# First version of a hand-synchronised causal cross-attention plus routed FFN kernel: five engine programs, SBUF overlays, PSUM bank plan and split-precision matmuls

A Trainium2 kernel in raw Bass, reviewed for correctness before it was run.

## The reference

~~~python
import numpy as np
import jax
import jax.numpy as jnp
def _softmax(x, axis=-1):
    return jax.nn.softmax(x, axis=axis)
def _gelu(x):
    return jax.nn.gelu(x, approximate=True)
def _silu(x):
    return jax.nn.silu(x)
def _sigmoid(x):
    return jax.nn.sigmoid(x)
def _layernorm(x, axis=-1, eps=1e-05):
    m = jnp.mean(x, axis=axis, keepdims=True)
    v = jnp.var(x, axis=axis, keepdims=True)
    return (x - m) / jnp.sqrt(v + eps)
def _scatter_add(tgt, idx, src, axis=0):
    return tgt.at[idx].add(src)
def _segment_sum(src, seg, n):
    return jax.ops.segment_sum(src, seg, n)
kernel_name = 'mk_xattn_ffn_d1_seqx_r4_c583c4'
def setup_inputs(seed: int=0):
    np.random.seed(seed)
    _w = jnp.asarray
    def _rec_inputs():
        import jax
        import jax.numpy as jnp
        _rk = jax.random.key(seed)
        x = -0.0002928 + 1 * jax.random.normal(jax.random.fold_in(_rk, 1), (2, 512, 256), jnp.float32)
        _lenS = 512 - jax.random.randint(jax.random.fold_in(_rk, 7), (2,), 0, max(1, 512 // 4) + 1, jnp.int32)
        _lenS2 = 1024 - jax.random.randint(jax.random.fold_in(_rk, 8), (2,), 0, max(1, 1024 // 4) + 1, jnp.int32)
        _ctx_1024P = jax.random.normal(jax.random.fold_in(_rk, 11), (2, 16, 256), jnp.float32)
        _ctx_1024c = jax.random.dirichlet(jax.random.fold_in(_rk, 511), 0.3 * jnp.ones((16,), jnp.float32), (2, 1024))
        _ctx_1024t = jnp.einsum('bsk,bkd->bsd', _ctx_1024c, _ctx_1024P)
        _ctx_1024t = _ctx_1024t * jax.lax.rsqrt(jnp.mean(jnp.square(_ctx_1024t)) + 1e-12) * 0.953939
        ctx_1024 = -1.39393e-06 + 0.999914 * (_ctx_1024t + 0.3 * jax.random.normal(jax.random.fold_in(_rk, 611), (2, 1024, 256), jnp.float32))
        return (x, ctx_1024)
    x, ctx_1024 = _rec_inputs()
    def _L0_xattn_setup():
        import jax, jax.numpy as jnp
        import numpy as np
        B, S, D, H = (2, 512, 256, 16)
        HD = D // H
        SCALE = HD ** (-0.5)
        NEG = -1000000000.0
        key = jax.random.key(seed)
        ks = jax.random.split(key, 7)
        w_std = 1.0 / np.sqrt(D)
        return {'query': jax.random.normal(ks[0], (B, S, D), dtype=jnp.float32), 'key': jax.random.normal(ks[1], (B, S, D), dtype=jnp.float32), 'value': jax.random.normal(ks[2], (B, S, D), dtype=jnp.float32), 'Wq': jax.random.normal(ks[3], (D, D), dtype=jnp.float32) * w_std, 'Wk': jax.random.normal(ks[4], (D, D), dtype=jnp.float32) * w_std, 'Wv': jax.random.normal(ks[5], (D, D), dtype=jnp.float32) * w_std, 'Wo': jax.random.normal(ks[6], (D, D), dtype=jnp.float32) * w_std}
    _L0_xattn_all = _L0_xattn_setup()
    _L0_xattn_in = {k: v for k, v in _L0_xattn_all.items() if k in ('Wq', 'Wk', 'Wv', 'Wo')}
    del _L0_xattn_all
    def _L0_ffn_setup():
        import jax, jax.numpy as jnp
        import numpy as np
        H = 256
        I = 1024
        E = 4
        LN_EPS = 1e-12
        def _layer_norm(x, gamma, beta, eps=LN_EPS):
            mu = jnp.mean(x, axis=-1, keepdims=True)
            var = jnp.mean(jnp.square(x - mu), axis=-1, keepdims=True)
            return (x - mu) * jax.lax.rsqrt(var + eps) * gamma + beta
        key = jax.random.key(seed)
        ks = jax.random.split(key, 8)
        B, S = (4, 128)
        scale = 0.02
        return {'hidden_states': jax.random.normal(ks[0], (B, S, H), jnp.float32), 'W_router': jax.random.normal(ks[1], (H, E), jnp.float32) * scale, 'W1': jax.random.normal(ks[2], (E, H, I), jnp.float32) * scale, 'b1': jax.random.normal(ks[3], (E, I), jnp.float32) * scale, 'Wo': jax.random.normal(ks[4], (I, H), jnp.float32) * scale, 'bo': jax.random.normal(ks[5], (H,), jnp.float32) * scale, 'ln_gamma': jnp.ones((H,), jnp.float32), 'ln_beta': jnp.zeros((H,), jnp.float32)}
    _L0_ffn_all = _L0_ffn_setup()
    _L0_ffn_in = {k: v for k, v in _L0_ffn_all.items() if k in ('W_router', 'W1', 'b1', 'Wo', 'bo', 'ln_gamma', 'ln_beta')}
    del _L0_ffn_all
    return {'x': x, 'ctx_1024': ctx_1024, 'L0_xattn_Wq': _L0_xattn_in['Wq'], 'L0_xattn_Wk': _L0_xattn_in['Wk'], 'L0_xattn_Wv': _L0_xattn_in['Wv'], 'L0_xattn_Wo': _L0_xattn_in['Wo'], 'L0_ffn_W_router': _L0_ffn_in['W_router'], 'L0_ffn_W1': _L0_ffn_in['W1'], 'L0_ffn_b1': _L0_ffn_in['b1'], 'L0_ffn_Wo': _L0_ffn_in['Wo'], 'L0_ffn_bo': _L0_ffn_in['bo'], 'L0_ffn_ln_gamma': _L0_ffn_in['ln_gamma'], 'L0_ffn_ln_beta': _L0_ffn_in['ln_beta']}
def reference(x, ctx_1024, L0_xattn_Wq, L0_xattn_Wk, L0_xattn_Wv, L0_xattn_Wo, L0_ffn_W_router, L0_ffn_W1, L0_ffn_b1, L0_ffn_Wo, L0_ffn_bo, L0_ffn_ln_gamma, L0_ffn_ln_beta):
    import jax
    import jax.numpy as jnp
    def _L0_xattn_ref(query, key, value, Wq, Wk, Wv, Wo):
        import jax, jax.numpy as jnp
        import numpy as np
        B, S, D, H = (2, 512, 256, 16)
        HD = D // H
        SCALE = HD ** (-0.5)
        NEG = -1000000000.0
        b, sq, d = query.shape
        sk = key.shape[1]
        q = (query @ Wq.T).reshape(b, sq, H, HD).transpose(0, 2, 1, 3)
        k = (key @ Wk.T).reshape(b, sk, H, HD).transpose(0, 2, 1, 3)
        v = (value @ Wv.T).reshape(b, sk, H, HD).transpose(0, 2, 1, 3)
        scores = jnp.einsum('bhqd,bhkd->bhqk', q, k) * SCALE
        causal = jnp.arange(sq)[:, None] >= jnp.arange(sk)[None, :]
        scores = jnp.where(causal[None, None], scores, NEG)
        attn = jax.nn.softmax(scores, axis=-1)
        out = jnp.einsum('bhqk,bhkd->bhqd', attn, v)
        out = out.transpose(0, 2, 1, 3).reshape(b, sq, d)
        return out @ Wo.T
    def _L0_ffn_ref(hidden_states, W_router, W1, b1, Wo, bo, ln_gamma, ln_beta):
        import jax, jax.numpy as jnp
        import numpy as np
        H = 256
        I = 1024
        E = 4
        LN_EPS = 1e-12
        def _layer_norm(x, gamma, beta, eps=LN_EPS):
            mu = jnp.mean(x, axis=-1, keepdims=True)
            var = jnp.mean(jnp.square(x - mu), axis=-1, keepdims=True)
            return (x - mu) * jax.lax.rsqrt(var + eps) * gamma + beta
        B, S, _ = hidden_states.shape
        x = hidden_states.reshape(-1, H)
        logits = x @ W_router
        expert_idx = jnp.argmax(logits, axis=-1)
        h = jnp.einsum('th,ehi->tei', x, W1) + b1
        h = jax.nn.gelu(h, approximate=False)
        onehot = jax.nn.one_hot(expert_idx, E, dtype=x.dtype)
        intermediate = jnp.einsum('te,tei->ti', onehot, h)
        y = intermediate @ Wo + bo + x
        y = _layer_norm(y, ln_gamma, ln_beta)
        return y.reshape(B, S, H)
    x = x + _L0_xattn_ref(_layernorm(x, axis=-1), ctx_1024, ctx_1024, L0_xattn_Wq, L0_xattn_Wk, L0_xattn_Wv, L0_xattn_Wo)
    x = x + _L0_ffn_ref(_layernorm(x, axis=-1), L0_ffn_W_router, L0_ffn_W1, L0_ffn_b1, L0_ffn_Wo, L0_ffn_bo, L0_ffn_ln_gamma, L0_ffn_ln_beta)
    return x
_drawn_inputs = setup_inputs
def setup_inputs(seed=0):
    import zlib
    import numpy as np
    out = dict(_drawn_inputs(seed))
    spreads = {'L0_ffn_ln_gamma': (1.0, 0.2), 'L0_ffn_ln_beta': (0.0, 0.1)}
    factors = {'L0_ffn_b1': 8.0, 'L0_ffn_bo': 5.794}
    for name, (base, spread) in spreads.items():
        noise = np.random.default_rng([zlib.crc32(name.encode()), seed]).standard_normal(out[name].shape)
        drawn = base * np.exp(spread * noise) if base else spread * noise
        out[name] = jnp.asarray(drawn.astype(out[name].dtype))
    for name, factor in factors.items():
        out[name] = (out[name] * factor).astype(out[name].dtype)
    return out
~~~

## The kernel

A first version; none has passed the check yet.

The kernel fuses layernorm, causal cross-attention, residual, a second layernorm and a top-1 routed FFN with its own layernorm, all in raw Bass with explicit semaphores. Queries and keys are cut into three bf16 parts stacked along the contraction, so one bf16 matmul of 96 rows gives near-fp32 scores. Two further rows carry minus the row maximum into the transposed scores, so Exp can run straight from PSUM. The FFN masks its input per expert and uses float32r high and low parts for W1, and late buffers overlay early ones so that everything fits in SBUF.

~~~python
import concourse.bass as bass
from concourse import mybir
from contextlib import ExitStack
def cross_attention_moe_ffn(nc: bass.Bass, x, ctxT, wqT, wkT, wvT, woT, w_router, w1, b1, wo, bo, gamma, beta, out):
    fp32, bf16, f32r = mybir.dt.float32, mybir.dt.bfloat16, mybir.dt.float32r
    ALU, ACT = mybir.AluOpType, mybir.ActivationFunctionType
    P = 128
    B, SQ, D = x.shape
    HD = 16
    H = D // HD
    SCALE = HD ** -0.5
    KC = D // P
    QT = SQ // P
    NT = B * QT
    HU = P // HD
    NU = B * KC
    GH = 4
    NG = B * H // GH
    GB = NG // B
    NH = B * H
    E, _, I = w1.shape
    IC = I // P
    LN_EPS, FFN_EPS = 1e-5, 1e-12
    PARTS_Q = (0, 0, 0, 1, 1, 2)
    PARTS_K = (0, 1, 2, 0, 1, 0)
    KROWS = HD * len(PARTS_Q)
    KROWS_M = KROWS + 2
    PCOLS = P * QT * (QT + 1) // 2
    NEG = -1.0e30
    LAG = 8
    AUG = 3
    PR = 8
    ctx = ExitStack()
    with ctx:
        SBUF_BASE = 16512
        place = {"next": SBUF_BASE}
        def width(shape, dt):
            n = mybir.dt.size(dt)
            for d in shape[1:]:
                n *= d
            return -(-n // 32) * 32
        def sb(name, shape, dt=fp32):
            at = place["next"]
            place["next"] = at + width(shape, dt)
            place[name] = at
            return nc.alloc_sbuf_tensor_at(name, shape, dt, offset=at)
        def over(name, shape, dt, first, skip=0):
            return nc.alloc_sbuf_tensor_at(name, shape, dt, offset=place[first] + skip)
        def sem(name):
            return ctx.enter_context(nc.semaphore(name))
        xs = sb("xs", [P, NT, D])
        xn = sb("xn", [P, NT, D])
        xnT = sb("xnT", [P, KC, B * SQ])
        ctxT_s = sb("ctxT_s", [P, KC, B, SQ])
        w1f = over("w1f", [P, 2, E, KC, P], fp32, "ctxT_s")
        wqkv = sb("wqkv", [P, 3, KC, D])
        g_ring = over("g_ring", [P, 2, SQ], fp32, "wqkv")
        wo_att = sb("wo_att", [P, GB, D])
        vaug = sb("vaug", [P, NT, H, 32])
        aug = sb("aug", [P, AUG, 2, HU, SQ], bf16)
        pT = sb("pT", [P, PR, PCOLS])
        split = sb("split", [P, 2, 3, SQ], bf16)
        rest = sb("rest", [P, 2, SQ])
        oT = sb("oT", [P, 2, SQ])
        rec = over("rec", [P, SQ], fp32, "wqkv", 4 * KC * 2 * D)
        onT = sb("onT", [P, GB, SQ])
        w1h = sb("w1h", [P, 2, E, KC, P], f32r)
        w1l = sb("w1l", [P, 2, E, KC, P], f32r)
        wo_s = sb("wo_s", [P, IC, D])
        wr_s = sb("wr_s", [P, KC, E])
        b1f = sb("b1f", [36, I])
        b1s = over("b1s", [36, I], f32r, "rest")
        gam = sb("gam", [P, D])
        bet = sb("bet", [P, D])
        bo_s = sb("bo_s", [P, D])
        junk = sb("junk", [P, SQ], bf16)
        mask = sb("mask", [P, SQ], bf16)
        ident = sb("ident", [P, P])
        identb = sb("identb", [P, P], bf16)
        ones_sq = sb("ones_sq", [P, P])
        sel = sb("sel", [P, P])
        mhalf = sb("mhalf", [P, QT])
        mmax = sb("mmax", [P, 2, QT, GH])
        mparts = sb("mparts", [P, 2, QT, 2, GH], bf16)
        mrow = sb("mrow", [2 * GH, 2, SQ], bf16)
        stats = sb("stats", [P, 3, NT, 6])
        mv = sb("mv", [P, 3, NT, 2])
        veps = sb("veps", [P, 3, NT])
        rstd = sb("rstd", [P, 3, NT])
        lg = sb("lg", [P, NT, E])
        lmax = sb("lmax", [P, NT])
        pri = sb("pri", [P, E])
        oh = sb("oh", [P, NT, 36])
        ohT = over("ohT", [36, B * SQ], f32r, "split")
        XB = E * KC * SQ * 4
        xmT = [[over(f"xmT{half}{part}", [P, E, KC, SQ], f32r, first, part * XB) for part in range(2)]
               for half, first in enumerate(("aug", "pT"))]
        xm_s = over("xm_s", [P, 2, E * D], fp32, "aug", 2 * XB)
        ps = ctx.enter_context(nc.psum_tensor("ps", [P, 8, 512], fp32))
        S0, T0, PO, PM = 0, 3, 6, 7
        ld_x = [sem(f"ld_x{b}") for b in range(B)]
        ld_ctx = [sem(f"ld_ctx{b}") for b in range(B)]
        ld_wq, ld_wk, ld_wv = sem("ld_wq"), sem("ld_wk"), sem("ld_wv")
        ld_small = sem("ld_small")
        ld_b1 = sem("ld_b1")
        ld_woT = sem("ld_woT")
        ld_wo = sem("ld_wo")
        ld_w1 = [sem("ld_w1a"), sem("ld_w1b")]
        zeroed = sem("zeroed")
        vzero = sem("vzero")
        stat_done = sem("stat_done")
        veps_done = sem("veps_done")
        rstd_done = sem("rstd_done")
        xn_done = sem("xn_done")
        pre_fill = sem("pre_fill")
        pre_act = sem("pre_act")
        pre_dve = sem("pre_dve")
        mid_done = sem("mid_done")
        low_done = sem("low_done")
        scr_done = [sem("scr_done0"), sem("scr_done1")]
        aug_done = [sem(f"aug_done{s}") for s in range(AUG)]
        s_fill = sem("s_fill")
        s_free = sem("s_free")
        m_done = sem("m_done")
        mh_done = sem("mh_done")
        mdma_done = [sem("mdma_done0"), sem("mdma_done1")]
        t_fill = sem("t_fill")
        t_free = sem("t_free")
        p_masked = sem("p_masked")
        pv_done = sem("pv_done")
        o_done = sem("o_done")
        pm_fill = sem("pm_fill")
        pm_free = sem("pm_free")
        on_done = sem("on_done")
        post_fill = sem("post_fill")
        post_act = sem("post_act")
        post_dve = sem("post_dve")
        oh_step = sem("oh_step")
        xm_done = sem("xm_done")
        b1_done = sem("b1_done")
        w1h_done = sem("w1h_done")
        w1l_done = sem("w1l_done")
        h_fill = sem("h_fill")
        g_done = sem("g_done")
        y_done = sem("y_done")
        xb_done = sem("xb_done")
        fin = sem("fin")
        z_done = sem("z_done")
        out_done = sem("out_done")
        scr = nc.dram_tensor("parts_scratch", (2 * NU, P, 3, SQ), bf16, kind="Internal").ap()
        PRE = []
        for b in range(B):
            PRE += [("xT", b * QT + t) for t in range(QT)]
            PRE += [("qk", 2 * (b * KC + c) + j) for c in range(KC) for j in range(2)]
            PRE += [("v", b * QT + t) for t in range(QT)]
        NPRE = len(PRE)
        def dve_jobs(i):
            return sum(k == "qk" for k, _ in PRE[:i])
        OPEN_JOBS = {GH - 1: [("mT", 0)], LAG - 1: [("mT", 1)]}
        STEPS = NH + 3
        STEP_JOBS = {}
        for n in range(STEPS):
            jobs = []
            g = (n + GH) // GH
            if n % GH == 0 and LAG // GH <= g < NG:
                jobs.append(("mT", g))
            if n % GH == 2 and n >= GH + 2:
                jobs.append(("R", (n - 6) // GH))
            if 0 <= n - (GB * GH + 3) < QT:
                jobs.insert(0, ("x1", n - (GB * GH + 3)))
            STEP_JOBS[n] = jobs
        PMJOBS = OPEN_JOBS[GH - 1] + OPEN_JOBS[LAG - 1] + [j for n in range(STEPS) for j in STEP_JOBS[n]]
        PM_AT = {j: i for i, j in enumerate(PMJOBS)}
        POST = [("x1", t) for t in range(QT, NT)]
        for b in range(B):
            POST += [("xT", b * QT + t) for t in range(QT)] + [("logits", b), ("ohT", b)]
            for t in range(b * QT, (b + 1) * QT):
                POST += [("xmA", t), ("xmB", t)]
        POST_AT = {j: i for i, j in enumerate(POST)}
        def post_act_before(i):
            return sum(k in ("xT", "ohT", "xmA", "xmB") for k, _ in POST[:i])
        def post_dve_before(i):
            return sum(k in ("x1", "logits", "xmA", "xmB") for k, _ in POST[:i])
        def ybank(t):
            return ps[:, 3 + t // 2, t % 2 * D:(t % 2 + 1) * D]
        T_COL = {0: 0, 1: 512, 3: 896, 2: 1024}
        T_LEN = {kt: (QT - kt) * P for kt in range(QT)}
        S_COL = {3: 0, 2: 512, 0: 896, 1: 1024}
        S_LEN = {qt: (qt + 1) * P for qt in range(QT)}
        block = ctx.enter_context(nc.Block())
        @block.sync
        def _(sp):
            for b in range(B):
                sp.dma_start(xs[:, b * QT:(b + 1) * QT, :],
                             x[b].rearrange("(t p) d -> p t d", p=P)).then_inc(ld_x[b], 16)
                if b == 0:
                    sp.dma_start(wqkv[:, 0, :, :], wqT.rearrange("(k p) n -> p k n", p=P)).then_inc(ld_wq, 16)
                sp.dma_start(ctxT_s[:, :, b, :], ctxT[b, :, 0:SQ].rearrange("(k p) s -> p k s", p=P)
                             ).then_inc(ld_ctx[b], 16)
                if b == 0:
                    sp.dma_start(wqkv[:, 1, :, :], wkT.rearrange("(k p) n -> p k n", p=P)).then_inc(ld_wk, 16)
                    sp.dma_start(wqkv[:, 2, :, :], wvT.rearrange("(k p) n -> p k n", p=P)).then_inc(ld_wv, 16)
            def stack(u):
                for j in range(2):
                    s = 2 * u + j
                    sp.wait_ge(low_done, s + 1)
                    sp.dma_start(scr[s], split[:, s % 2, :, :]).then_inc(scr_done[s % 2], 16)
                    if u >= AUG and j == 0:
                        sp.wait_ge(t_fill, 2 * HU * (u - AUG + 1))
                    sp.wait_ge(scr_done[s % 2], 16 * (s // 2 + 1))
                    for r, part in enumerate(PARTS_K if j else PARTS_Q):
                        sp.dma_start(aug[r * HD:(r + 1) * HD, u % AUG, j, :, :],
                                     scr[s, :, part, :].rearrange("(h d) t -> d h t", d=HD)
                                     ).then_inc(aug_done[u % AUG], 16)
            def maxima(g):
                u, h0 = g * GH // HU, g * GH % HU
                sp.wait_ge(pm_free, PM_AT[("mT", g)] + 1)
                for part in range(2):
                    sp.dma_start(aug[KROWS + part:KROWS + part + 1, u % AUG, 0, h0:h0 + GH, :],
                                 mrow[part * GH:(part + 1) * GH, g % 2, :]).then_inc(mdma_done[g % 2], 16)
            def load_w1(c):
                if c >= 2:
                    sp.wait_ge(w1l_done, c - 1)
                for e in range(E):
                    sp.dma_start(w1f[:, c % 2, e, :, :], w1[e, :, c * P:(c + 1) * P].rearrange(
                        "(k p) i -> p k i", p=P)).then_inc(ld_w1[c % 2], 16)
            for u in range(AUG):
                stack(u)
                if u == 1:
                    sp.wait_ge(zeroed, 5)
                    for r in range(GH):
                        sp.dma_start(wo_att[32 * r:32 * r + HD, :, :], woT.rearrange(
                            "(g r d) n -> r d g n", r=GH, d=HD)[r]).then_inc(ld_woT, 16)
                    sp.dma_start(wo_s[:], wo.rearrange("(c p) n -> p c n", p=P)).then_inc(ld_wo, 16)
            maxima(0)
            maxima(1)
            sp.wait_ge(pre_act, NPRE)
            load_w1(0)
            load_w1(1)
            maxima(2)
            stack(AUG)
            for g in range(3, NG):
                maxima(g)
            for c in range(2, IC):
                load_w1(c)
            for t in range(NT):
                b = t // QT
                sp.wait_ge(z_done, t + 1)
                sp.dma_start(out[b, (t % QT) * P:(t % QT + 1) * P, :], xn[:, t, :]).then_inc(out_done, 16)
            sp.wait_ge(out_done, 16 * NT)
        @block.gpsimd
        def _(pool):
            nc.gpsimd.memset(ones_sq[:], 1.0).then_inc(veps_done, 1)
            nc.gpsimd.memset(mask[:], 0.0).then_inc(veps_done, 1)
            nc.gpsimd.memset(mhalf[:], -0.5).then_inc(veps_done, 1)
            nc.gpsimd.memset(wo_att[:], 0.0).then_inc(zeroed, 1)
            for e in range(E):
                nc.gpsimd.memset(pri[:, e:e + 1], float(E - e)).then_inc(veps_done, 1)
            pool.wait_ge(veps_done, 7)
            nc.gpsimd.affine_select(out=ident[:], in_=ones_sq[:], compare_op=ALU.is_equal, fill=0.0, base=0,
                                    pattern=[[-1, P]], channel_multiplier=1).then_inc(zeroed, 1)
            nc.gpsimd.affine_select(out=identb[:], in_=ones_sq[:], compare_op=ALU.is_equal, fill=0.0, base=0,
                                    pattern=[[-1, P]], channel_multiplier=1).then_inc(zeroed, 1)
            nc.gpsimd.affine_select(out=mask[:, SQ - P:SQ], in_=mask[:, SQ - P:SQ], compare_op=ALU.is_ge, fill=NEG,
                                    base=0, pattern=[[-1, P]], channel_multiplier=1).then_inc(zeroed, 1)
            nc.gpsimd.affine_select(out=sel[:].rearrange("p (j r) -> p j r", r=32),
                                    in_=ones_sq[:].rearrange("p (j r) -> p j r", r=32),
                                    compare_op=ALU.is_equal, fill=0.0, base=-HD,
                                    pattern=[[-32, GH], [0, 32]], channel_multiplier=1).then_inc(zeroed, 1)
            own = 7
            pool.wait_ge(zeroed, 5)
            pool.dma_start(wr_s[:], w_router.rearrange("(k p) e -> p k e", p=P)).then_inc(ld_small, 16)
            pool.dma_start(gam[:], gamma[None, :].to_broadcast([P, D])).then_inc(ld_small, 16)
            pool.dma_start(bet[:], beta[None, :].to_broadcast([P, D])).then_inc(ld_small, 16)
            pool.dma_start(bo_s[:], bo[None, :].to_broadcast([P, D])).then_inc(ld_small, 16)
            pool.wait_ge(vzero, 4)
            pool.dma_start(b1f[0:E, :], b1).then_inc(ld_b1, 16)
            pool.dma_start(b1f[32:32 + E, :], b1).then_inc(ld_b1, 16)
            def row_scale(which, b, eps, ready):
                nonlocal own
                t = slice(b * QT, (b + 1) * QT)
                pool.wait_ge(stat_done, ready)
                nc.gpsimd.tensor_scalar(veps[:, which, t], mv[:, which, t, 1], eps, None, ALU.add).then_inc(veps_done, 1)
                own += 1
                pool.wait_ge(veps_done, own)
                nc.gpsimd.tensor_tensor(rstd[:, which, t], veps[:, which, t], mhalf[:, 0:QT], ALU.pow
                                        ).then_inc(rstd_done, 1)
            for b in range(B):
                row_scale(0, b, LN_EPS, b + 1)
            for b in range(B):
                for c in range(KC):
                    for j in range(2):
                        s = 2 * (b * KC + c) + j
                        pool.wait_ge(mid_done, s + 1)
                        nc.gpsimd.tensor_tensor(split[:, s % 2, 2, :], rest[:, s % 2, :], split[:, s % 2, 1, :],
                                                ALU.subtract).then_inc(low_done, 1)
            for n in range(NH):
                pool.wait_ge(t_free, 2 * n + 2)
                pt = pT[:, n % PR, :]
                three = pt.rearrange("p (a b) -> p a b", b=2 * P)[:, 0:5:2, 0:P]
                nc.gpsimd.affine_select(out=three, in_=three, compare_op=ALU.is_ge, fill=0.0, base=0,
                                        pattern=[[0, 3], [1, P]], channel_multiplier=-1)
                one = pt[:, T_COL[3]:T_COL[3] + P]
                nc.gpsimd.affine_select(out=one, in_=one, compare_op=ALU.is_ge, fill=0.0, base=0,
                                        pattern=[[1, P]], channel_multiplier=-1).then_inc(p_masked, 1)
                if n == GB * GH + 3 + QT:
                    row_scale(1, 0, LN_EPS, B + 1)
            row_scale(1, 1, LN_EPS, B + 2)
            for c in range(IC):
                pool.wait_ge(w1h_done, c + 1)
                nc.gpsimd.tensor_tensor(w1l[:, c % 2], w1f[:, c % 2], w1h[:, c % 2].bitcast(fp32),
                                        ALU.subtract).then_inc(w1l_done, 1)
                if c == 1:
                    pool.wait_ge(ld_small, 16 * 4)
                    for b in range(B):
                        t = slice(b * QT, (b + 1) * QT)
                        pool.wait_ge(xm_done, (b + 1) * QT)
                        nc.gpsimd.tensor_tensor(xn[:, t, :], xn[:, t, :], bo_s[:].rearrange(
                            "p (o d) -> p o d", o=1).to_broadcast([P, QT, D]), ALU.add).then_inc(xb_done, 1)
                        nc.gpsimd.tensor_tensor(xs[:, t, :], xs[:, t, :], bet[:].rearrange(
                            "p (o d) -> p o d", o=1).to_broadcast([P, QT, D]), ALU.add).then_inc(xb_done, 1)
            for b in range(B):
                row_scale(2, b, FFN_EPS, 2 * B + b + 1)
        @block.scalar
        def _(act):
            for i, (kind, k) in enumerate(PRE):
                act.wait_ge(pre_fill, i + 1)
                bank = ps[:, i % 8, :]
                if kind == "xT":
                    nc.scalar.copy(xnT[:, :, k * P:(k + 1) * P], bank[:, 0:KC * P].rearrange(
                        "p (c t) -> p c t", c=KC)).then_inc(pre_act, 1)
                elif kind == "qk":
                    if k >= 2:
                        act.wait_ge(scr_done[k % 2], 16 * (k // 2))
                    nc.scalar.activation(split[:, k % 2, 0, :], bank, ACT.Copy,
                                         scale=1.0 if k % 2 else SCALE).then_inc(pre_act, 1)
                else:
                    act.wait_ge(vzero, 4)
                    nc.scalar.copy(vaug[:, k, :, 0:HD], bank[:, 0:D].rearrange("p (h d) -> p h d", d=HD)
                                   ).then_inc(pre_act, 1)
            def take_o(g):
                act.wait_ge(pv_done, g + 1)
                if g >= 2:
                    act.wait_ge(on_done, g - 1)
                nc.scalar.copy(oT[:, g % 2, :], ps[:, PO, :]).then_inc(o_done, 1)
            for n in range(NH):
                if n >= PR:
                    act.wait_ge(pv_done, n // GH - 1)
                act.wait_ge(t_fill, 2 * n + 1)
                nc.scalar.activation(pT[:, n % PR, 0:512], ps[:, T0, :], ACT.Exp).then_inc(t_free, 1)
                act.wait_ge(t_fill, 2 * n + 2)
                nc.scalar.activation(pT[:, n % PR, 512:PCOLS], ps[:, T0 + 1:T0 + 3, :].rearrange(
                    "p a b -> p (a b)")[:, 0:PCOLS - 512], ACT.Exp).then_inc(t_free, 1)
                if n % GH == 1 and n >= GH + 1:
                    take_o((n - 5) // GH)
            take_o(NG - 1)
            def cut_w1(c):
                act.wait_ge(ld_w1[c % 2], 16 * E * (c // 2 + 1))
                if c >= 2:
                    act.wait_ge(h_fill, 2 * (c - 1))
                nc.scalar.copy(w1h[:, c % 2], w1f[:, c % 2]).then_inc(w1h_done, 1)
            for c in range(2):
                cut_w1(c)
            for i, (kind, t) in enumerate(POST):
                if kind not in ("xT", "ohT", "xmA", "xmB"):
                    continue
                act.wait_ge(post_fill, i + 1)
                bank = ps[:, i % 8, :]
                if kind == "xT":
                    nc.scalar.copy(xnT[:, :, t * P:(t + 1) * P], bank[:, 0:KC * P].rearrange(
                        "p (c t) -> p c t", c=KC)).then_inc(post_act, 1)
                elif kind == "ohT":
                    nc.scalar.copy(ohT[:, t * SQ:(t + 1) * SQ], bank[0:36, :]).then_inc(post_act, 1)
                else:
                    e0 = 0 if kind == "xmA" else 2
                    half, c0 = t // QT, (t % QT) * P
                    nc.scalar.copy(xmT[half][0][:, e0:e0 + 2, :, c0:c0 + P], bank.rearrange(
                        "p (e k t) -> p e k t", e=2, k=KC)).then_inc(post_act, 1)
            for c in range(IC):
                for half in range(2):
                    i = 2 * c + half
                    act.wait_ge(h_fill, i + 1)
                    if i >= 2:
                        act.wait_ge(y_done, i - 1)
                    nc.scalar.activation(g_ring[:, i % 2, :], ps[:, i % 3, :], ACT.Gelu).then_inc(g_done, 1)
                if 2 <= c + 2 < IC:
                    cut_w1(c + 2)
        @block.vector
        def _(dve):
            nc.vector.memset(vaug[:], 0.0).then_inc(fin, 1)
            dve.wait_ge(fin, 1)
            nc.vector.memset(vaug[:, :, :, HD:HD + 1], 1.0).then_inc(vzero, 1)
            nc.vector.memset(oh[:], 0.0).then_inc(vzero, 1)
            nc.vector.memset(aug[KROWS:KROWS_M, :, 1, :, :], 1.0).then_inc(vzero, 1)
            nc.vector.memset(b1f[:], 0.0).then_inc(vzero, 1)
            own = 1
            def row_stats(which, src, b):
                nonlocal own
                for t in range(b * QT, (b + 1) * QT):
                    nc.vector.bn_stats(stats[:, which, t, :], src(t)).then_inc(fin, 1)
                own += QT
                dve.wait_ge(fin, own)
                for t in range(b * QT, (b + 1) * QT):
                    last = nc.vector.bn_aggr(mv[:, which, t, :], stats[:, which, t, :])
                last.then_inc(stat_done, 1)
            def normalise(which, src, dst, t, signal):
                nc.vector.tensor_scalar(dst, src, mv[:, which, t, 0:1], rstd[:, which, t:t + 1],
                                        ALU.subtract, ALU.mult).then_inc(signal, 1)
            for b in range(B):
                dve.wait_ge(ld_x[b], 16)
                row_stats(0, lambda t: xs[:, t, :], b)
                dve.wait_ge(rstd_done, b + 1)
                for t in range(b * QT, (b + 1) * QT):
                    normalise(0, xs[:, t, :], xn[:, t, :], t, xn_done)
            for i, (kind, k) in enumerate(PRE):
                if kind != "qk":
                    continue
                dve.wait_ge(pre_act, i + 1)
                if k >= 2:
                    dve.wait_ge(low_done, k - 1)
                nc.vector.scalar_tensor_tensor(out=rest[:, k % 2, :], in0=ps[:, i % 8, :],
                                               scalar=1.0 if k % 2 else SCALE, in1=split[:, k % 2, 0, :],
                                               op0=ALU.mult, op1=ALU.subtract).then_inc(pre_dve, 1)
                dve.wait_ge(pre_dve, dve_jobs(i) + 1)
                nc.vector.tensor_copy(split[:, k % 2, 1, :], rest[:, k % 2, :]).then_inc(mid_done, 1)
            dve.wait_ge(zeroed, 5)
            def head_max(n):
                g, j = n // GH, n % GH
                for k, tiles in enumerate(((3,), (2, 0), (1,))):
                    dve.wait_ge(s_fill, 3 * n + k + 1)
                    for qt in tiles:
                        c = S_COL[qt]
                        last = nc.vector.tensor_tensor_reduce(
                            out=junk[:, 0:S_LEN[qt]], in0=ps[:, S0 + c // 512, c % 512:c % 512 + S_LEN[qt]],
                            in1=mask[:, SQ - S_LEN[qt]:SQ], scale=1.0, scalar=NEG, op0=ALU.add, op1=ALU.max,
                            accum_out=mmax[:, g % 2, qt, j:j + 1])
                    last.then_inc(s_free, 1)
                if j == GH - 1:
                    if g >= 2:
                        dve.wait_ge(pm_fill, PM_AT[("mT", g - 2)] + 1)
                    dve.wait_ge(s_free, 3 * n + 3)
                    nc.vector.tensor_scalar(mparts[:, g % 2, :, 0, :], mmax[:, g % 2, :, :], -1.0, None,
                                            ALU.mult).then_inc(mh_done, 1)
                    dve.wait_ge(mh_done, g + 1)
                    nc.vector.scalar_tensor_tensor(out=mparts[:, g % 2, :, 1, :], in0=mmax[:, g % 2, :, :],
                                                   scalar=-1.0, in1=mparts[:, g % 2, :, 0, :],
                                                   op0=ALU.mult, op1=ALU.subtract).then_inc(m_done, 1)
            def pm_job(kind, g):
                at = PM_AT[(kind, g)]
                dve.wait_ge(pm_fill, at + 1)
                if kind == "mT":
                    if g >= 2:
                        dve.wait_ge(mdma_done[g % 2], 32 * (g // 2))
                    nc.vector.tensor_copy(mrow[:, g % 2, :], ps[0:2 * GH, PM, 0:SQ // 2].bitcast(bf16)
                                          ).then_inc(pm_free, 1)
                elif kind == "R":
                    nc.vector.reciprocal(rec[:], ps[:, PM, :]).then_inc(pm_free, 1)
                    dve.wait_ge(pm_free, at + 1)
                    nc.vector.tensor_tensor(onT[:, g % GB, :], oT[:, g % 2, :], rec[:], ALU.mult
                                            ).then_inc(on_done, 1)
                else:
                    nc.vector.tensor_tensor(xs[:, g, :], xs[:, g, :], ps[:, PM, 0:D], ALU.add).then_inc(pm_free, 1)
                    if g == QT - 1:
                        dve.wait_ge(pm_free, at + 1)
                        second_norm(0)
            def second_norm(b):
                row_stats(1, lambda t: xs[:, t, :], b)
                dve.wait_ge(rstd_done, B + b + 1)
                for t in range(b * QT, (b + 1) * QT):
                    normalise(1, xs[:, t, :], xn[:, t, :], t, xn_done)
            for n in range(LAG):
                head_max(n)
                for job in OPEN_JOBS.get(n, []):
                    pm_job(*job)
            for n in range(STEPS):
                if n + LAG < NH:
                    head_max(n + LAG)
                for job in STEP_JOBS[n]:
                    pm_job(*job)
            dve.wait_ge(ld_b1, 32)
            nc.vector.tensor_copy(b1s[:], b1f[:]).then_inc(fin, 1)
            own += 1
            dve.wait_ge(fin, own)
            nc.vector.tensor_tensor(b1s[32:36, :], b1f[32:36, :], b1s[32:36, :].bitcast(fp32), ALU.subtract
                                    ).then_inc(b1_done, 1)
            for i, (kind, t) in enumerate(POST):
                bank = ps[:, i % 8, :]
                if kind == "x1":
                    dve.wait_ge(post_fill, i + 1)
                    nc.vector.tensor_tensor(xs[:, t, :], xs[:, t, :], bank[:, 0:D], ALU.add).then_inc(post_dve, 1)
                    if t % QT == QT - 1:
                        b = t // QT
                        dve.wait_ge(post_dve, post_dve_before(i) + 1)
                        second_norm(b)
                elif kind == "logits":
                    b = t
                    ts = slice(b * QT, (b + 1) * QT)
                    dve.wait_ge(post_fill, i + 1)
                    nc.vector.tensor_copy(lg[:, ts, :], bank[:, 0:QT * E].rearrange("p (t e) -> p t e", e=E)
                                          ).then_inc(post_dve, 1)
                    dve.wait_ge(post_dve, post_dve_before(i) + 1)
                    step = 5 * b
                    nc.vector.tensor_reduce(lmax[:, ts], lg[:, ts, :], mybir.AxisListType.X, ALU.max
                                            ).then_inc(oh_step, 1)
                    dve.wait_ge(oh_step, step + 1)
                    nc.vector.tensor_tensor(lg[:, ts, :], lg[:, ts, :], lmax[:, ts].rearrange(
                        "p (t o) -> p t o", o=1).to_broadcast([P, QT, E]), ALU.is_equal).then_inc(oh_step, 1)
                    dve.wait_ge(oh_step, step + 2)
                    nc.vector.tensor_tensor(lg[:, ts, :], lg[:, ts, :], pri[:].rearrange(
                        "p (o e) -> p o e", o=1).to_broadcast([P, QT, E]), ALU.mult).then_inc(oh_step, 1)
                    dve.wait_ge(oh_step, step + 3)
                    nc.vector.tensor_reduce(lmax[:, ts], lg[:, ts, :], mybir.AxisListType.X, ALU.max
                                            ).then_inc(oh_step, 1)
                    dve.wait_ge(oh_step, step + 4)
                    for c0 in (0, 32):
                        last = nc.vector.tensor_tensor(oh[:, ts, c0:c0 + E], lg[:, ts, :], lmax[:, ts].rearrange(
                            "p (t o) -> p t o", o=1).to_broadcast([P, QT, E]), ALU.is_equal)
                    last.then_inc(oh_step, 1)
                    dve.wait_ge(oh_step, step + 5)
                elif kind == "xmA":
                    if t >= 2:
                        dve.wait_ge(post_fill, POST_AT[("xmB", t - 2)] + 1)
                    for e in range(E):
                        last = nc.vector.tensor_scalar(xm_s[:, t % 2, e * D:(e + 1) * D], xn[:, t, :],
                                                       oh[:, t, e:e + 1], None, ALU.mult)
                    last.then_inc(xm_done, 1)
                if kind in ("xmA", "xmB"):
                    e0 = 0 if kind == "xmA" else 2
                    half, c0 = t // QT, (t % QT) * P
                    dve.wait_ge(post_act, post_act_before(i) + 1)
                    nc.vector.tensor_tensor(xmT[half][1][:, e0:e0 + 2, :, c0:c0 + P],
                                            bank.rearrange("p (e k t) -> p e k t", e=2, k=KC),
                                            xmT[half][0][:, e0:e0 + 2, :, c0:c0 + P].bitcast(fp32),
                                            ALU.subtract).then_inc(post_dve, 1)
            dve.wait_ge(ld_small, 16 * 4)
            for b in range(B):
                dve.wait_ge(y_done, 2 * (IC - 1) + b + 1)
                dve.wait_ge(xb_done, 2 * b + 2)
                for t in range(b * QT, (b + 1) * QT):
                    nc.vector.tensor_tensor(xn[:, t, :], ybank(t), xn[:, t, :], ALU.add).then_inc(fin, 1)
                own += QT
                dve.wait_ge(fin, own)
                row_stats(2, lambda t: xn[:, t, :], b)
                dve.wait_ge(rstd_done, 2 * B + b + 1)
                for t in range(b * QT, (b + 1) * QT):
                    normalise(2, xn[:, t, :], xn[:, t, :], t, fin)
                own += QT
                dve.wait_ge(fin, own)
                for t in range(b * QT, (b + 1) * QT):
                    nc.vector.tensor_tensor(xn[:, t, :], xn[:, t, :], gam[:], ALU.mult).then_inc(fin, 1)
                own += QT
                dve.wait_ge(fin, own)
                for t in range(b * QT, (b + 1) * QT):
                    nc.vector.tensor_tensor(xn[:, t, :], xn[:, t, :], xs[:, t, :], ALU.add).then_inc(z_done, 1)
        @block.tensor
        def _(pe):
            pe.wait_ge(zeroed, 5)
            for i, (kind, k) in enumerate(PRE):
                b = i // (NPRE // B)
                if i >= 8:
                    if PRE[i - 8][0] == "qk":
                        pe.wait_ge(pre_dve, dve_jobs(i - 8) + 1)
                    else:
                        pe.wait_ge(pre_act, i - 7)
                bank = ps[:, i % 8, :]
                if kind == "xT":
                    pe.wait_ge(xn_done, k + 1)
                    for c in range(KC):
                        last = nc.tensor.transpose(bank[:, c * P:(c + 1) * P], xn[:, k, c * P:(c + 1) * P], ident[:])
                elif kind == "qk":
                    u, j = k // 2, k % 2
                    if j == 0:
                        pe.wait_ge(ld_wq, 16)
                        pe.wait_ge(pre_act, b * (NPRE // B) + QT)
                    else:
                        pe.wait_ge(ld_wk, 16)
                        pe.wait_ge(ld_ctx[b], 16)
                    for c in range(KC):
                        src = ctxT_s[:, c, b, :] if j else xnT[:, c, b * SQ:(b + 1) * SQ]
                        last = nc.tensor.matmul(bank, wqkv[:, j, c, u % KC * P:(u % KC + 1) * P], src,
                                                start=(c == 0), stop=(c == KC - 1))
                else:
                    pe.wait_ge(ld_wv, 16)
                    for c in range(KC):
                        last = nc.tensor.matmul(bank[:, 0:D], ctxT_s[:, c, b, k % QT * P:(k % QT + 1) * P],
                                                wqkv[:, 2, c, :], start=(c == 0), stop=(c == KC - 1))
                last.then_inc(pre_fill, 1)
            pe.wait_ge(pre_act, NPRE)
            pe.wait_ge(pre_dve, 2 * NU)
            pe.wait_ge(vzero, 4)
            def scores(n):
                u, h = n // HU, n % HU
                if h == 0:
                    pe.wait_ge(aug_done[u % AUG], 16 * 2 * len(PARTS_Q) * (u // AUG + 1))
                for k, tiles in enumerate(((3,), (2, 0), (1,))):
                    if n >= 1:
                        pe.wait_ge(s_free, 3 * (n - 1) + k + 1)
                    for qt in tiles:
                        c = S_COL[qt]
                        last = nc.tensor.matmul(ps[:, S0 + c // 512, c % 512:c % 512 + S_LEN[qt]],
                                                aug[0:KROWS, u % AUG, 0, h, qt * P:(qt + 1) * P],
                                                aug[0:KROWS, u % AUG, 1, h, 0:S_LEN[qt]], start=True, stop=True)
                    last.then_inc(s_fill, 1)
            def scores_T(n):
                u, h = n // HU, n % HU
                if n % GH == 0:
                    g = n // GH
                    pe.wait_ge(mdma_done[g % 2], 32 * (g // 2 + 1))
                for k, tiles in enumerate(((0,), (1, 3), (2,))):
                    if n >= 1 and k < 2:
                        pe.wait_ge(t_free, 2 * (n - 1) + k + 1)
                    for kt in tiles:
                        c = T_COL[kt]
                        last = nc.tensor.matmul(ps[:, T0 + c // 512, c % 512:c % 512 + T_LEN[kt]],
                                                aug[0:KROWS_M, u % AUG, 1, h, kt * P:(kt + 1) * P],
                                                aug[0:KROWS_M, u % AUG, 0, h, kt * P:SQ], start=True, stop=True)
                    if k != 1:
                        last.then_inc(t_fill, 1)
            def weigh(g):
                pe.wait_ge(p_masked, GH * (g + 1))
                if g >= 1:
                    pe.wait_ge(o_done, g)
                b = g // GB
                for kt in range(QT):
                    for j in range(GH):
                        n = g * GH + j
                        last = nc.tensor.matmul(ps[32 * j:32 * j + 32, PO, kt * P:SQ],
                                                vaug[:, b * QT + kt, n % H, :],
                                                pT[:, n % PR, T_COL[kt]:T_COL[kt] + T_LEN[kt]],
                                                start=(kt == 0), stop=(kt == QT - 1), skip_group_check=True)
                last.then_inc(pv_done, 1)
            def times_wo(dst, t):
                for g in range(GB):
                    last = nc.tensor.matmul(dst, onT[:, g, t % QT * P:(t % QT + 1) * P], wo_att[:, g, :],
                                            start=(g == 0), stop=(g == GB - 1))
                return last
            def pm_job(kind, g):
                at = PM_AT[(kind, g)]
                if at >= 1:
                    pe.wait_ge(pm_free, at)
                if kind == "mT":
                    pe.wait_ge(m_done, g + 1)
                    for qt in range(QT):
                        last = nc.tensor.transpose(ps[0:2 * GH, PM, qt * P // 2:(qt + 1) * P // 2].bitcast(bf16),
                                                   mparts[:, g % 2, qt, :, :].rearrange("p a b -> p (a b)"),
                                                   identb[:])
                elif kind == "R":
                    pe.wait_ge(o_done, g + 1)
                    last = nc.tensor.matmul(ps[:, PM, :], sel[:], oT[:, g % 2, :], start=True, stop=True)
                else:
                    if g == 0:
                        pe.wait_ge(ld_woT, 16 * GH)
                        pe.wait_ge(on_done, GB)
                    last = times_wo(ps[:, PM, 0:D], g)
                last.then_inc(pm_fill, 1)
            for n in range(LAG):
                scores(n)
                for job in OPEN_JOBS.get(n, []):
                    pm_job(*job)
            for n in range(STEPS):
                if n + LAG < NH:
                    scores(n + LAG)
                if n < NH:
                    scores_T(n)
                if n % GH == 1 and n >= GH + 1:
                    weigh((n - GH - 1) // GH)
                for job in STEP_JOBS[n]:
                    pm_job(*job)
            pe.wait_ge(s_free, 3 * NH)
            pe.wait_ge(t_free, 2 * NH)
            pe.wait_ge(pm_free, len(PMJOBS))
            for i, (kind, t) in enumerate(POST):
                if i >= 8:
                    if POST[i - 8][0] in ("xT", "ohT"):
                        pe.wait_ge(post_act, post_act_before(i - 8) + 1)
                    else:
                        pe.wait_ge(post_dve, post_dve_before(i - 8) + 1)
                bank = ps[:, i % 8, :]
                if kind == "x1":
                    pe.wait_ge(on_done, NG)
                    last = times_wo(bank[:, 0:D], t)
                elif kind == "xT":
                    pe.wait_ge(xn_done, NT + t + 1)
                    for c in range(KC):
                        last = nc.tensor.transpose(bank[:, c * P:(c + 1) * P], xn[:, t, c * P:(c + 1) * P], ident[:])
                elif kind == "logits":
                    pe.wait_ge(ld_small, 16 * 4)
                    pe.wait_ge(post_act, post_act_before(POST_AT[("xT", t * QT + QT - 1)]) + 1)
                    for j in range(QT):
                        for c in range(KC):
                            tt = t * QT + j
                            last = nc.tensor.matmul(bank[:, j * E:(j + 1) * E], xnT[:, c, tt * P:(tt + 1) * P],
                                                    wr_s[:, c, :], start=(c == 0), stop=(c == KC - 1))
                elif kind == "ohT":
                    pe.wait_ge(oh_step, 5 * (t + 1))
                    for j in range(QT):
                        last = nc.tensor.transpose(bank[0:36, j * P:(j + 1) * P], oh[:, t * QT + j, :], ident[:])
                else:
                    if kind == "xmA":
                        pe.wait_ge(xm_done, t + 1)
                    e0 = 0 if kind == "xmA" else 2
                    for j in range(2 * KC):
                        c0 = e0 * D + j * P
                        last = nc.tensor.transpose(bank[:, j * P:(j + 1) * P], xm_s[:, t % 2, c0:c0 + P], ident[:])
                last.then_inc(post_fill, 1)
            pe.wait_ge(post_act, post_act_before(len(POST)))
            pe.wait_ge(post_dve, post_dve_before(len(POST)))
            pe.wait_ge(b1_done, 1)
            pe.wait_ge(ld_wo, 16)
            def hidden(i):
                c, half = i // 2, i % 2
                if half == 0:
                    pe.wait_ge(w1l_done, c + 1)
                if i >= 3:
                    pe.wait_ge(g_done, i - 2)
                bank = ps[:, i % 3, :]
                nc.tensor.matmul(bank, b1s[:, c * P:(c + 1) * P], ohT[:, half * SQ:(half + 1) * SQ],
                                 start=True, stop=False)
                for e in range(E):
                    for k in range(KC):
                        for w, part in ((w1h, 0), (w1l, 0), (w1h, 1)):
                            last = nc.tensor.matmul(bank, w[:, c % 2, e, k, :], xmT[half][part][:, e, k, :],
                                                    start=False, stop=(w is w1h and part == 1 and e == E - 1
                                                                       and k == KC - 1))
                last.then_inc(h_fill, 1)
            def share(i):
                c, half = i // 2, i % 2
                pe.wait_ge(g_done, i + 1)
                for j in range(QT):
                    last = nc.tensor.matmul(ybank(half * QT + j), g_ring[:, i % 2, j * P:(j + 1) * P],
                                            wo_s[:, c, :], start=(c == 0 and j % 2 == 0), stop=(c == IC - 1),
                                            skip_group_check=True)
                last.then_inc(y_done, 1)
            hidden(0)
            for i in range(1, 2 * IC):
                hidden(i)
                share(i - 1)
            share(2 * IC - 1)
def kernel(x, ctx_1024, L0_xattn_Wq, L0_xattn_Wk, L0_xattn_Wv, L0_xattn_Wo, L0_ffn_W_router, L0_ffn_W1, L0_ffn_b1,
           L0_ffn_Wo, L0_ffn_bo, L0_ffn_ln_gamma, L0_ffn_ln_beta):
    import numpy as np
    import concourse.bacc as bacc
    from concourse import mybir
    from concourse.bass_utils import run_bass_kernel_spmd
    laid = {
        "x": x, "ctxT": np.transpose(ctx_1024, (0, 2, 1)),
        "wqT": np.transpose(L0_xattn_Wq), "wkT": np.transpose(L0_xattn_Wk), "wvT": np.transpose(L0_xattn_Wv),
        "woT": np.transpose(L0_xattn_Wo), "w_router": L0_ffn_W_router, "w1": L0_ffn_W1, "b1": L0_ffn_b1,
        "wo": L0_ffn_Wo, "bo": L0_ffn_bo, "gamma": L0_ffn_ln_gamma, "beta": L0_ffn_ln_beta,
    }
    nc = bacc.Bacc("TRN2", target_bir_lowering=False, num_devices=1)
    arrays, aps = {}, []
    for name, a in laid.items():
        a = np.ascontiguousarray(a)
        arrays[f"in_{name}"] = a
        aps.append(nc.dram_tensor(f"in_{name}", a.shape, mybir.dt.from_np(a.dtype), kind="ExternalInput").ap())
    out = nc.dram_tensor("out_x", arrays["in_x"].shape, mybir.dt.float32, kind="ExternalOutput").ap()
    cross_attention_moe_ffn(nc, *aps, out)
    r = run_bass_kernel_spmd(nc, [arrays], core_ids=[0])
    return r.results[0]["out_x"]
~~~

## The check

The check is the build for the chip, then a run in the instruction-level simulator with its race detector on. The run must end, and the outputs must be finite and agree with the reference within bounds. The ways it can end:

A. it passes
B. a data race: two accesses to the same memory (SBUF, PSUM or DRAM) that nothing orders, a PSUM bank conflict among them
C. a semaphore race: a wait that different increments can meet, or an increment or clear that is not ordered with a wait and can change what the wait sees
D. deadlock or hang: instructions wait on each other for ever, whether the build finds the cycle, the simulator stops, or the run times out
E. NaN or inf turns up in an output or on the way
F. wrong values: finite, but they differ from the reference by more than the check allows
G. a read of memory that was never written or still holds another tile's data, or an access out of bounds
H. the build refuses the kernel: no space, an operand or instruction that the hardware rules do not allow, or a check of the builder such as low-precision accumulation
I. the chip stops the program with an error

## The review, before the run

Sizes: NH=32 heads, NG=8 groups, NU=4 units, 24 PRE jobs, 32 POST jobs, STEPS=35.

**SBUF.** Summing the `sb` calls from 16512 ends at 228800, under 229376 (224 KiB). `xmT` needs 32768 bytes in `aug`, and `xm_s` ends at 40960 of 49152. `rec` starts at 4096 in `wqkv`, behind `g_ring`.

**Overlay lifetimes.**
- `w1f` over `ctxT_s` waits for `pre_act` 24.
- `b1s` over `rest` follows Pool's last read through `low_done`, the stack DMAs, `aug_done`, PE and `s_fill`.
- `ohT`, `xmT` and `xm_s` are written only after PE has entered POST.

**PSUM.**
- Scores use banks 0-2, transposed scores 3-5, PO 6 and PM 7.
- Bank 1 holds columns 0:384 and 384:512 under one `s_free` step.
- `t_fill` skips k=1, so the second Exp waits for banks 4 and 5 together.
- PO is rewritten only after `o_done`, and R(7) has waited for `o_done` 8 before POST takes bank 6.
- In `weigh`, each start clears only its own 32-partition quadrant. This matches the Trainium skill's PSUM page, where the zero region is bank × quadrants.
- In `share`, the even tile's start clears the bank's bits, so the odd tile overwrites first.
- At `y_done` 15, DVE reads banks 3-4 while PE writes 5-6.

**Deadlock candidates.**
- At step 22, DVE blocks in `second_norm(0)` until Pool has masked head 23. `head_max(30)` and the `pm_free` increment precede that block. PE can therefore run R(4), scores(31) and scores_T(23), and ACT can supply `t_free` 48. It resolves.
- `stack(3)` waits for `t_fill` 16, which is step 7. That step needs only maxima 0 and 1, both issued earlier.
- `cut_w1(2)` needs `h_fill` 2 and `w1l_done` 1, both available.

**Counts.**
- `aug_done` is 12×16=192 per unit, waited at 192 and 384.
- `mdma_done` is 32 per group of one parity, and the next group of that parity cannot issue before DVE has seen the previous 32.
- `scr_done`, `ld_w1` and `ld_small` are waited only at full totals.
- `stat_done` reaches 6, and `xn_done` 16. `fin` matches `own` throughout.

**Ring reuse.**
- `pT` waits for `pv_done >= n//4-1`, which covers head n-8.
- `oT` waits for `on_done`. `onT` slot 0 is overwritten by R(4), queued behind x1(3) in the same step.
- `mparts` waits for the transpose of g-2. `w1h` and `w1l` wait for `h_fill`.

**Initialisation.** `vaug` is zeroed, with ones in column 16. `wo_att` is zeroed before its DMA. `aug` key rows 96-97 are ones. `b1f` rows 4-31 are zero.

**Numerics.**
- The six part products leave about 2^-24 error. The shift uses the same value in numerator and denominator, so its rounding cancels.
- Unmasked upper-triangle Exp arguments stay moderate before `affine_select` clears them.
- The tie-break `pri` = E-e picks the first maximum, as argmax does. Both eps values match, and Gelu is the exact form.

**Same-engine hazards.** The skill's VectorE page says its DRAIN does not make a same-engine read-after-write safe. Close producer-consumer pairs wait explicitly, for example on `fin`, `mh_done`, `s_free`, `oh_step` or `pre_dve`. Others, such as `mv` before `normalise`, are ordered through another engine. Even the second `vaug` memset waits on the first.

**Least trusted place.** `out=junk[:, 0:S_LEN[qt]]` in `head_max` is rewritten four times per head with no completion wait in between. These are only write-after-write accesses on one FIFO engine, and nothing reads `junk`. They matter only if the detector demands a semaphore there.

**Builder doubts.** The `maxima` DMA pairs [1,4,512] with [4,512], equal in element count and equal after dropping the 1. Pool `pow`, the positional `tensor_reduce` arguments and Pool writing float32r also depend on the builder. No shown rule forbids them.

Chances: A 57%, B 15%, C 2%, D 4%, E 2%, F 6%, G 2%, H 11%, I 1%.

Forecast: A

## The result

The version failed with a data race.

~~~text
RaceCondition: Single-core race (core 0)
WRITE(junk_74) without proper synchronization with prior op WRITE(junk_74) which is DVE instruction #46, but this WRITE is only synchronized with DVE instructions through #44.
Prior Instruction I-887 : DVE TENSOR_TENSOR_REDUCE_ADD_MAX wait:S[s_fill]>=1 out=[dt.bfloat16@junk_74_set:[[512, 128], [1, 512]], dt.float32@mmax_81_set+12:[[32, 128], [1, 1]]] in=[dt.float32@ps_set:[[4096, 128], [1, 512]], dt.bfloat16@mask_75_set:[[512, 128], [1, 512]], -1000000000000000000000000000000, 1] isa_opcode=174 verify=True op_name=TENSOR_TENSOR_REDUCE_ADD_MAX rd1_en=True subdim=0 shape=CustomDveShape.TTSS imm2=0.0 row=1 perf_max=0 stateful=False 
Current Instruction I-889 : DVE TENSOR_TENSOR_REDUCE_ADD_MAX wait:S[s_fill]>=2 out=[dt.bfloat16@junk_74_set:[[512, 128], [1, 384]], dt.float32@mmax_81_set+8:[[32, 128], [1, 1]]] in=[dt.float32@ps_set+512:[[4096, 128], [1, 384]], dt.bfloat16@mask_75_set+128:[[512, 128], [1, 384]], -1000000000000000000000000000000, 1] isa_opcode=174 verify=True op_name=TENSOR_TENSOR_REDUCE_ADD_MAX rd1_en=True subdim=0 shape=CustomDveShape.TTSS imm2=0.0 row=1 perf_max=0 stateful=False 
~~~

## The repair

A later version passed the same check. Against the failing version:

~~~diff
--- before.py
+++ after.py
@@ -73,7 +73,6 @@
         gam = sb("gam", [P, D])
         bet = sb("bet", [P, D])
         bo_s = sb("bo_s", [P, D])
-        junk = sb("junk", [P, SQ], bf16)
         mask = sb("mask", [P, SQ], bf16)
         ident = sb("ident", [P, P])
         identb = sb("identb", [P, P], bf16)
@@ -430,8 +429,9 @@
                     dve.wait_ge(s_fill, 3 * n + k + 1)
                     for qt in tiles:
                         c = S_COL[qt]
+                        scores = ps[:, S0 + c // 512, c % 512:c % 512 + S_LEN[qt]]
                         last = nc.vector.tensor_tensor_reduce(
-                            out=junk[:, 0:S_LEN[qt]], in0=ps[:, S0 + c // 512, c % 512:c % 512 + S_LEN[qt]],
+                            out=scores, in0=scores,
                             in1=mask[:, SQ - S_LEN[qt]:SQ], scale=1.0, scalar=NEG, op0=ALU.add, op1=ALU.max,
                             accum_out=mmax[:, g % 2, qt, j:j + 1])
                     last.then_inc(s_free, 1)
@@ -454,6 +454,8 @@
                     nc.vector.tensor_copy(mrow[:, g % 2, :], ps[0:2 * GH, PM, 0:SQ // 2].bitcast(bf16)
                                           ).then_inc(pm_free, 1)
                 elif kind == "R":
+                    if g >= 1:
+                        dve.wait_ge(on_done, g)
                     nc.vector.reciprocal(rec[:], ps[:, PM, :]).then_inc(pm_free, 1)
                     dve.wait_ge(pm_free, at + 1)
                     nc.vector.tensor_tensor(onT[:, g % GB, :], oT[:, g % 2, :], rec[:], ALU.mult
~~~

## Which parts matter

Each of these was run through the same check:

- only the part of the repair at lines 433 to 434 (from `last = nc.vector.tensor_tensor_reduce(`) of the failing version: failed with a data race ("RaceCondition: Single-core race (core 0) / WRITE(rec_63) without proper synchronization with prior op READ(rec_63) which is DVE instruction #353, but this WRITE is only synchronized with DVE instructions through #352. / Prior Instruction I-1216 : DVE TensorTensor wait:S[pm_free]>=18 out=[dt.float32@onT_64_set+512:[[2048, 128], [1, 512]]] in=[dt.float32@oT_62_set+512:[[1024, 128], [1, 512]], dt.float32@rec_63_set:[[512, 128], [1, 512]]] op=AluOpType.mult  update:S[on_done]++1")
- only the part of the repair at lines 457 to 457 (from `nc.vector.reciprocal(rec[:], ps[:, PM, :]).then_inc(pm_free, 1)`) of the failing version: failed with a data race, as before
- the repair without its part at lines 76 to 76 (from `junk = sb("junk", [P, SQ], bf16)`) of the failing version: passed the check
- the repair without its part at lines 457 to 457 (from `nc.vector.reciprocal(rec[:], ps[:, PM, :]).then_inc(pm_free, 1)`) of the failing version: failed with a data race ("RaceCondition: Single-core race (core 0) / WRITE(rec_63) without proper synchronization with prior op READ(rec_63) which is DVE instruction #353, but this WRITE is only synchronized with DVE instructions through #352. / Prior Instruction I-1215 : DVE TensorTensor wait:S[pm_free]>=18 out=[dt.float32@onT_64_set+512:[[2048, 128], [1, 512]]] in=[dt.float32@oT_62_set+512:[[1024, 128], [1, 512]], dt.float32@rec_63_set:[[512, 128], [1, 512]]] op=AluOpType.mult  update:S[on_done]++1")

## Why

The fault is in `head_max`, in the scratch output of `tensor_tensor_reduce`: `out=junk[:, 0:S_LEN[qt]]`. Every call writes from column 0 of the single buffer `junk`, so any two calls overlap. Only `mmax` is wanted.

The message is the first overlapping pair.
- I-887 waits for `s_fill` 1 and writes `mmax` at +12, which is qt 3, j 0. That is head 0, k 0, writing 512 columns of `junk`.
- I-889 waits for `s_fill` 2 and writes `mmax` at +8, which is qt 2 of the same head, writing 384 columns.

Nothing between the two tells DVE that the first has completed. The wait `dve.wait_ge(s_fill, 3 * n + k + 1)` follows PE, and for `n` = 0 PE does not wait for `s_free`.

The tick numbers agree. DVE issues 5 memsets, then 2 × 12 statistics and normalise instructions, then 8 pairs for the "qk" jobs, 45 in all. The first reduce is therefore #46. The eighth `pre_dve` increment comes from #44; DVE waited for it before its last `tensor_copy`, and PE in `pe.wait_ge(pre_dve, 2 * NU)`, hence "through #44".

By the code, other pairs are open too. In tiles `(2, 0)` no wait stands between the two writes. At head 1's first tile, for example, PE has waited only for the previous head's first `s_free`. DVE itself waits for `s_free` only when `j == GH - 1`.

The repair at lines 433 to 434 writes each reduce back over its own scores (`out=scores, in0=scores`).
- The four tiles lie at disjoint PSUM columns: 0:512, 512:896, 896:1024 and 1024:1280.
- Across heads, PE refills a tile group only after that group's `s_free`, and DVE waits for `s_fill` after that. The new write is thus ordered after the old one.
- The scores are not read again, because `scores_T` computes its own product.

This removes the shared buffer, so it cures the pair and does not hide it.

That part alone uncovered a second race, in `rec`. The prior instruction waits for `pm_free` 18, so its job has `at` = 17. Counting `PMJOBS` gives R(5) at step 26; offset +512 in both `onT` and `oT` fits g = 5. The next writer of `rec` is the reciprocal of R(6) at step 30.
- PE's R(6) waits for `pm_free` 18, which is R(5)'s reciprocal (#352).
- PE's R(6) also waits for `o_done` 7. `take_o(6)` waited only for `on_done` 5, which is R(4).
- R(5)'s multiply (#353) is therefore not covered.

R(4) to R(5) is covered, because `head_max(31)` at step 23 waits on `s_free` after R(4)'s multiply. After step 23 no `head_max` remains. By the same count R(6) to R(7) is open too; no run reports it.

The added `dve.wait_ge(on_done, g)` orders each reciprocal after the previous group's multiply. It is a real ordering edge, and its increment comes from an earlier DVE instruction, so it cannot deadlock.

The runs decide which lines matter. The scratch change alone fails on `rec`, and the `on_done` wait alone fails as before. The repair without the removal of the `junk` declaration passes, so that removal is only tidying. A smaller cure for `junk`, such as separate slots or waits on `s_free`, was not run.

## On a chip

Overlapping writes to `junk` could not change the result, since no line reads `junk`; that rests on the code. For `rec`, an early overwrite would corrupt R(5)'s multiply, but no evidence shown says it can happen: the Trainium skill's page "VectorE: DVE Perf Modes" measures stale reads after writes on the same engine without a semaphore, not this write after a read.

## The review in hindsight

The review named the right line as least trusted, `out=junk[:, 0:S_LEN[qt]]`, and the right kind of pair, but forecast A with B at 15%. The step that went wrong is the weight put on "These are only write-after-write accesses on one FIFO engine, and nothing reads `junk`." The facts in it hold, and the next sentence left the detector's demand open, but the forecast took issue order as ordering and an unread buffer as exempt. The check reported two unordered writes to the same memory although the data is not used.

The code already held the counter-evidence, and the review quoted it: "Even the second `vaug` memset waits on the first." `nc.vector.memset(vaug[:], 0.0).then_inc(fin, 1)` followed by `dve.wait_ge(fin, 1)` is exactly a write-after-write pair on DVE with a completion wait. Holding `head_max` to that standard shows no wait for the earlier write's completion between the `junk` writes of head 0.

The second race was missed as well. "Ring reuse" lists `pT`, `oT`, `onT`, `mparts`, `w1h` and `w1l`, but not the single-slot `rec`, which the review mentions only for its offset. The paragraph on same-engine hazards treats producer-consumer pairs. Asking what orders the reciprocal of R(g) after the multiply of R(g-1) would have led to steps 26 and 30, between which `head_max` no longer supplies a wait.

## What to carry to other kernels

In hand-synchronised code, list every single-slot scratch buffer, including outputs nobody reads, and ask for a completion wait or an explicit drain between each overlapping write and the accesses before it on the same engine, matmuls and transposes on TensorE apart, unless they write one PSUM bank and quadrant from different row tiles of one tiling mode. Here the detector did not accept issue order on one engine, for write after write or for write after read. Check the last trips of a loop separately: `rec` was ordered by another job's waits until that job ran out. Writing a scratch output over its own input, as the repair did, is one option; check that the input is dead, that its refill waits for the writer's completion, and that the memory takes the output's dtype.
